# A change to a kernel

A Trainium2 kernel in Tile for eight cores. Each change is traced through the code before it is run; then its result is given, and at the end why.

## The inputs

From the reference program:

~~~python
kernel_name = 'mk_cond_resid_d2_seqx_r4_4d42ba'
~~~

The reference program's inputs, by name, type and shape, before any split over the cores:

~~~text
x: bfloat16 [32, 256, 256]
cond_1024: bfloat16 [32, 256]
L0_cond_base_up: bfloat16 [256, 256]
L0_cond_base_down: bfloat16 [256, 256]
L0_cond_ln_gamma: bfloat16 [256]
L0_cond_ln_beta: bfloat16 [256]
L0_cond_W1: bfloat16 [256, 256]
L0_cond_bias1: bfloat16 [256]
L0_cond_W2: bfloat16 [256, 8192]
L0_cond_bias2: bfloat16 [8192]
L1_cond_W: bfloat16 [256, 512]
L1_cond_b: bfloat16 [256]
L1_cond_alpha: bfloat16 [256]
~~~

## The kernel

This version passes the check below.

~~~python
import concourse.bass as bass
import concourse.tile as tile
from concourse import mybir
from concourse.masks import make_identity
from concourse.kernels.custom_comms.mesh import tile_mesh_allgather_device, tile_mesh_alltoall_device
from concourse.libnrt import PhysicalAddress, get_dma_mask_from_physical
from concourse.replica_groups import logical_to_physical_core_id
BF = mybir.dt.bfloat16
F32 = mybir.dt.float32
ACT = mybir.ActivationFunctionType
ALU = mybir.AluOpType
AX = mybir.AxisListType
CORES = ("core_a", "core_b", "hbm")
GROUP = [list(range(8))]
ALSO = {"j": "J", "l": "K", "P": "p", "E": "e", "M": "m", "R": "w", "c": "O", "C": "Q", "t": "r"}
ORDER = (
    "v-G1V-G0g1u-g0m1f1M0Z-s1B1Y-X-J1f0G2x1K1s0G3y1g2a1J0b1g3m2h1K0B0g1x0M3f2m1a0y0q1s2f1b0j2B2g0K2x2s1M0y2a2f3r1j1"
    "h0P1b2s3x1K1q0g2J3y1a1f0m2E1b1x3s0h2q2g1l3r0P0J0B3f2y3a3K0m1s2b3x0h1p2g3q1y0r2J2f1a0m3b0K2s1x2r1h3p1g0y2q3a2J1"
    "f3m0b2e0E2r3s3l1h0x1g2q0J3y1f0a1p3m2s0b1x3h2K3g1q2P0a3J0e1f2y3h1K0s2r0m1b3E3x0r2g3q1y0a0f1J2h3m3s1P2K2q3x2b0f3"
    "J1r1e0a2g0y2K1s3P1E2b2m0h0x1g2q0r3y1f0J3a1h2m2E1s0b1P3q2x3g1r0f2l3J0h1m1y3p0s2q1a3x0f1K0r2b3e3J2o1i1g3y0p2a0m3"
    "O1Q1b0e0h3g0x2S1h0K2q3m0a2f3y2q0f0E2b2s3o0i0R0P3g2j3t3h2O0Q0K3m2x3L1q2S0y3f2a3L2R2E3b3o2i2g3c2C2h3m3S2k2q3f3R1"
    "L0o3i3w3L3c3C3k3S3k1k0"
)
TOL_Z, TOL_MIN, TOL_MAX = 2.0 ** -10, 2.0 ** -6, 2.0 ** -4
SECANT = 0.85
def input_shard_spec():
    return {
        "x": (CORES, None, None),
        "L0_cond_W2": (None, CORES),
        "L0_cond_bias2": (CORES,),
    }
def kernel(tc, ins, outs):
    nc = tc.nc
    out = outs[0]
    pid = nc.sync.partition_id()
    from contextlib import ExitStack
    with ExitStack() as es:
        sb = es.enter_context(tc.sbuf_pool(name="sb", bufs=1))
        wk = es.enter_context(tc.sbuf_pool(name="wk", bufs=6))
        def tl(shape, dt, name):
            return sb.tile(shape, dt, name=name)
        def load(eng, name, shape, src, dt=BF):
            t = tl(shape, dt, name)
            eng.dma_start(out=t[:], in_=src)
            return t
        ident = tl([128, 128], BF, "ident")
        make_identity(nc, ident[:])
        mask = tl([32, 4], F32, "mask")
        warm = tl([1, 8], F32, "warm")
        nc.vector.memset(warm[:], 0.0)
        onerow = tl([1, 256], BF, "onerow")
        nc.vector.memset(onerow[:], 1.0)
        mhalf = tl([32, 1], F32, "mhalf")
        nc.vector.memset(mhalf[:], -0.5)
        hT = tl([128, 2, 32], BF, "hT")
        wsh = tl([128, 8, 32], BF, "wsh")
        wall = tl([128, 8, 32], BF, "wall")
        a1T = tl([32, 256], BF, "a1T")
        b2T = tl([32, 256], BF, "b2T")
        xT = tl([128, 2, 1024], BF, "xT")
        whT = tl([128, 2, 256], BF, "whT")
        wzT = tl([128, 2, 256], BF, "wzT")
        wuT = tl([128, 2, 256], BF, "wuT")
        leak = tl([128, 2], F32, "leak")
        nleak = tl([128, 2], F32, "nleak")
        leak0 = tl([128, 2], F32, "leak0")
        nleak0 = tl([128, 2], F32, "nleak0")
        dleak = tl([128, 2, 128], BF, "dleak")
        midT = tl([128, 2, 1024], BF, "midT")
        um = tl([32, 4, 256], BF, "um")
        vm = tl([32, 4, 256], BF, "vm")
        zT = tl([128, 4, 2, 256], BF, "zT")
        ident2 = tl([128, 128], BF, "ident2")
        nident = tl([128, 128], BF, "nident")
        H = [tl([128, 2, 258], BF, f"H{b}") for b in range(4)]
        psum = es.enter_context(tc.psum_pool(name="psum", bufs=4))
        def bank_a(shape, dt=F32):
            return psum.tile(shape, dt, name="A")
        def bank_b(shape, dt=F32):
            return psum.tile(shape, dt, name="B")
        def mm(*a, **k):
            nc.tensor.matmul(*a, skip_group_check=True, **k)
        def gate_z(p, b):
            for k in range(2):
                for o in range(2):
                    mm(p[:, o, :], wzT[:, k, o * 128:(o + 1) * 128], zT[:, b, k, :], start=o == 0 and k == 0, stop=o == 1 and k == 1)
        def gate_bias(p):
            for o in range(2):
                mm(p[:, o, :], brow[:, o * 128:(o + 1) * 128], onerow[:], start=False, stop=o == 1)
        EN = mybir.EngineType
        with tc.manual_schedule(engines={EN.PE, EN.SP, EN.Activation, EN.DVE, EN.Pool}):
            cond = load(nc.sync, "cond", [32, 256], ins["cond_1024"][:, :])
            vec = tl([128, 3, 2], BF, "vec")
            gam, bet, bi1 = (ins[k].rearrange("(p k) -> p k", k=2) for k in ("L0_cond_ln_gamma", "L0_cond_ln_beta", "L0_cond_bias1"))
            nc.sync.dma_start(out=vec[:, 0, :], in_=gam)
            nc.sync.dma_start(out=vec[:, 1, :], in_=bet)
            nc.sync.dma_start(out=vec[:, 2, :], in_=bi1)
            w1 = load(nc.sync, "w1", [128, 2, 256], ins["L0_cond_W1"].rearrange("(p k) i -> p k i", k=2))
            xt = tl([128, 8, 256], BF, "xt")
            xv = ins["x"].rearrange("b (h p) d -> p (b h) d", p=128)
            w2 = load(nc.sync, "w2", [128, 2, 1024], ins["L0_cond_W2"].rearrange("(p k) i -> p k i", k=2))
            nc.sync.dma_start(out=xt[:, 0:4, :], in_=xv[:, 0:4, :])
            bias2 = load(nc.sync, "bias2", [128, 8], ins["L0_cond_bias2"].rearrange("(p r) -> p r", r=8))
            wd = load(nc.sync, "wd", [128, 2, 256], ins["L0_cond_base_down"].rearrange("(k p) i -> p k i", p=128))
            wl = load(nc.sync, "wl", [128, 2, 512], ins["L1_cond_W"].rearrange("(k p) i -> p k i", p=128))
            h0 = load(nc.sync, "h0", [4, 256], ins["cond_1024"][bass.ds(pid * 4, 4), :])
            nc.sync.dma_start(out=xt[:, 4:8, :], in_=xv[:, 4:8, :])
            nc.scalar.activation(warm[:], warm[:], ACT.Gelu)
            zero = tl([128, 512], BF, "zero")
            nc.vector.memset(zero[:], 0.0)
            def keep_busy(n):
                t = bank_b([128, 512])
                for i in range(n):
                    nc.tensor.matmul(t[:], zero[:, 0:128], zero[:], start=True, stop=True)
            keep_busy(7)
            def tr(dst, srcs, eng):
                n = len(srcs) * 128
                t = bank_b([128, n], BF)
                for j, s in enumerate(srcs):
                    nc.tensor.transpose(t[:, j * 128:(j + 1) * 128], s, ident[:])
                eng(dst, t[:])
            vcopy, scopy = nc.vector.tensor_copy, nc.scalar.copy
            def x_pair(j):
                cs = slice(j * 512, (j + 1) * 512)
                for k in range(2):
                    tr(xT[:, k, cs], [xt[:, j * 4 + n, k * 128:(k + 1) * 128] for n in range(4)], (vcopy, scopy)[k])
            mid = {}
            def mid_base(j, l):
                mid[j, l] = bank_a([128, 512])
                for k in range(2):
                    mm(mid[j, l][:], wd[:, k, l * 128:(l + 1) * 128], xT[:, k, j * 512:(j + 1) * 512], start=k == 0, stop=False)
            def mid_end(j, l):
                mm(mid[j, l][:], b2T[:, l * 128:(l + 1) * 128], pair(um, j), start=False, stop=True)
                nc.scalar.activation(midT[:, l, j * 512:(j + 1) * 512], mid[j, l][:], ACT.Gelu)
            stat = wk.tile([32, 6], F32, name="stat")
            nc.vector.bn_stats(stat[:], cond[:])
            mv = wk.tile([32, 2], F32, name="mv")
            nc.vector.bn_aggr(mv[:], stat[:])
            vpe = wk.tile([32, 1], F32, name="vpe")
            nc.vector.tensor_scalar(vpe[:], mv[:, 1:2], 1e-5, None, op0=ALU.add)
            rstd = wk.tile([32, 1], F32, name="rstd")
            nc.gpsimd.tensor_tensor(rstd[:], vpe[:], mhalf[:], op=ALU.pow)
            nc.gpsimd.memset(mask[:], 1.0)
            nc.gpsimd.affine_select(out=mask[:], in_=mask[:], compare_op=ALU.is_ge, fill=0.0, base=0,
                                    pattern=[[-8, 4]], channel_multiplier=1)
            nc.gpsimd.affine_select(out=mask[:], in_=mask[:], compare_op=ALU.is_ge, fill=0.0, base=7,
                                    pattern=[[8, 4]], channel_multiplier=-1)
            for b in range(4):
                nc.gpsimd.memset(H[b][:], 0.0)
            cn = wk.tile([32, 256], BF, name="cn")
            nc.vector.tensor_scalar(cn[:], cond[:], mv[:, 0:1], rstd[:], op0=ALU.subtract, op1=ALU.mult)
            vecf = tl([128, 3, 2], F32, "vecf")
            nc.vector.tensor_copy(vecf[:, 0:2, :], vec[:, 0:2, :])
            cT = wk.tile([128, 2, 32], BF, name="cT")
            t = bank_b([128, 2, 32], BF)
            for k in range(2):
                nc.tensor.transpose(t[:, k, :], cn[:, k::2], ident[0:32, 0:32])
            keep_busy(1)
            for k in range(2):
                nc.vector.tensor_scalar(cT[:, k, :], t[:, k, :], vecf[:, 0, k:k + 1], vecf[:, 1, k:k + 1], op0=ALU.mult, op1=ALU.add)
            nc.vector.tensor_copy(vecf[:, 2, :], vec[:, 2, :])
            for i in range(2):
                t = bank_b([128, 32])
                for k in range(2):
                    nc.tensor.matmul(t[:], w1[:, k, i::2], cT[:, k, :], start=k == 0, stop=k == 1)
                nc.scalar.activation(hT[:, i, :], t[:], ACT.Gelu, bias=vecf[:, 2, i:i + 1])
            keep_busy(2)
            t = bank_b([128, 8, 32])
            w2v = w2[:].rearrange("p k (d r) -> p k d r", r=8)
            for r in range(8):
                for k in range(2):
                    nc.tensor.matmul(t[:, r, :], w2v[:, k, :, r], hT[:, k, :], start=k == 0, stop=k == 1)
            nc.vector.tensor_tensor(
                wsh[:].rearrange("p s (b r) -> p (s b) r", r=8), t[:].rearrange("p r b -> p b r"),
                bias2[:].unsqueeze(1).to_broadcast([128, 32, 8]), op=ALU.add)
            tile_mesh_alltoall_device(tc, wall[:], wsh[:], replica_groups=GROUP)
            nc.vector.tensor_scalar(ident2[:], ident[:], 2.0, None, op0=ALU.mult)
            nc.vector.tensor_scalar(nident[:], ident[:], -1.0, None, op0=ALU.mult)
            def rows(dst, s):
                t = bank_b([32, 256], BF)
                for k in range(2):
                    nc.tensor.transpose(t[:, k * 128:(k + 1) * 128], wall[:, 2 * s + k, :], ident[:])
                nc.vector.tensor_copy(dst[:], t[:])
            def low_rank_mm(s, src, j):
                ts = []
                for b in (2 * j, 2 * j + 1):
                    t = bank_b([32, 256])
                    for k in range(2):
                        nc.tensor.matmul(t[:], wall[:, 2 * s + k, :], src[:, k, b * 256:(b + 1) * 256], start=k == 0, stop=k == 1)
                    ts.append(t)
                return ts
            def low_rank_out(dst, ts, j, split):
                for q, t in enumerate(ts):
                    b = 2 * j + q
                    if split and q:
                        nc.scalar.activation(dst[:, b, :], t[:], ACT.Copy, scale=mask[:, b:b + 1])
                    else:
                        nc.vector.tensor_scalar(dst[:, b, :], t[:], mask[:, b:b + 1], None, op0=ALU.mult)
            def low_rank(dst, s, src, j, split):
                low_rank_out(dst, low_rank_mm(s, src, j), j, split)
            def pair(v, j):
                return v[:, 2 * j:2 * j + 2, :].rearrange("p b t -> p (b t)")
            def z_base(j, bank, split):
                cs = slice(j * 512, (j + 1) * 512)
                zp = []
                for l in range(2):
                    t = bank([128, 2, 256])
                    tf = t[:].rearrange("p b t -> p (b t)")
                    for k in range(2):
                        nc.tensor.matmul(tf, wuT[:, k, l * 128:(l + 1) * 128], midT[:, k, cs], start=k == 0, stop=False)
                    if l and split:
                        nc.tensor.matmul(tf, ident2[:], xT[:, l, cs], start=False, stop=False)
                    zp.append((t, tf))
                return zp
            def z_end(j, zp):
                for l in range(2):
                    nc.tensor.matmul(zp[l][1], a1T[:, l * 128:(l + 1) * 128], pair(vm, j), start=False, stop=True)
            def z_add(j, zp, l):
                nc.vector.scalar_tensor_tensor(zT[:, 2 * j:2 * j + 2, l, :], xT[:, l, j * 512:(j + 1) * 512].rearrange("p (b t) -> p b t", b=2),
                                               2.0, zp[l][0][:], op0=ALU.mult, op1=ALU.add)
            def z_copy(j, zp, l):
                nc.scalar.copy(zT[:, 2 * j:2 * j + 2, l, :], zp[l][0][:])
            x_pair(0)
            wu = load(nc.scalar, "wu", [128, 2, 256], ins["L0_cond_base_up"].rearrange("(k p) i -> p k i", p=128))
            alpha = load(nc.scalar, "alpha", [128, 2], ins["L1_cond_alpha"].rearrange("(k p) -> p k", p=128))
            brow = load(nc.scalar, "brow", [1, 256], ins["L1_cond_b"][:].unsqueeze(0))
            tr(wzT[:].rearrange("p k o -> p (k o)"), [wl[:, o, 256 + k * 128:256 + (k + 1) * 128] for k in range(2) for o in range(2)], vcopy)
            tr(whT[:].rearrange("p k o -> p (k o)"), [wl[:, o, k * 128:(k + 1) * 128] for k in range(2) for o in range(2)], scopy)
            mid_base(0, 0)
            mid_base(0, 1)
            x_pair(1)
            rows(b2T, 3)
            low_rank(um, 2, xT, 0, True)
            low_rank(um, 2, xT, 1, False)
            mid_end(0, 0)
            mid_end(0, 1)
            tr(wuT[:].rearrange("p k o -> p (k o)"), [wu[:, o, k * 128:(k + 1) * 128] for k in range(2) for o in range(2)], vcopy)
            mid_base(1, 0)
            mid_base(1, 1)
            mid_end(1, 0)
            mid_end(1, 1)
            rows(a1T, 0)
            low_rank(vm, 1, midT, 0, False)
            t = bank_b([128, 2, 4], BF)
            for k in range(2):
                nc.tensor.transpose(t[:, k, :], h0[:, k * 128:(k + 1) * 128], ident[0:4, 0:4])
            for b in range(4):
                nc.vector.tensor_copy(H[b][:, :, 1:2], t[:, :, b:b + 1])
            nc.gpsimd.tensor_scalar(leak[:], alpha[:], -1.0, 1.0, op0=ALU.mult, op1=ALU.add)
            nc.gpsimd.tensor_scalar(nleak[:], leak[:], -1.0, None, op0=ALU.mult)
            nc.gpsimd.tensor_scalar(leak0[:], leak[:], SECANT, None, op0=ALU.mult)
            nc.gpsimd.tensor_scalar(nleak0[:], leak[:], -SECANT, None, op0=ALU.mult)
            for k in range(2):
                nc.gpsimd.tensor_scalar(dleak[:, k, :], ident[:], leak[:, k:k + 1], None, op0=ALU.mult)
            z0 = z_base(0, bank_a, True)
            z_end(0, z0)
            z_add(0, z0, 0)
            nc.scalar.activation(warm[:], warm[:], ACT.Sigmoid)
            z_copy(0, z0, 1)
        obs = [tl([128, 512], BF, f"ob{b}") for b in range(4)]
        evs = [tl([128, 8, 512], BF, f"ev{b}") for b in range(4)]
        flag = tl([128, 4], BF, "flag")
        lim = tl([128, 4], F32, "lim")
        size = tl([128, 4], F32, "size")
        big = tl([128, 4], F32, "big")
        flags = tl([128, 8, 4], BF, "flags")
        ov = out.rearrange("(r b) (h p) d -> b p r h d", r=8, p=128)
        def flat(t):
            return t.rearrange("p k t -> p (k t)")
        if True:
            def gate_add(b, d):
                for k in range(2):
                    for o in range(2):
                        mm(P[b][:, o, 1:256], whT[:, k, o * 128:(o + 1) * 128], d[k], start=False, stop=o == 1 and k == 1)
            def evaluate(b, h, f=None):
                g = wk.tile([128, 2, 256], BF, name="g")
                nc.scalar.activation(g[:], P[b][:], ACT.Sigmoid)
                gz = wk.tile([128, 2, 256], BF, name="gz")
                nc.vector.tensor_tensor(gz[:], g[:], zT[:, b, :, :], op=ALU.mult)
                q = bank_b([128, 2, 256])
                for k in range(2):
                    mm(q[:, k, :], dleak[:, k, :], h[:, k, 1:257], start=k == 0, stop=False)
                mm(flat(q[:]), ident[:], flat(gz[:]), start=False, stop=True)
                if f is None:
                    f = wk.tile([128, 2, 256], BF, name="f")
                    f = f[:]
                nc.scalar.activation(f, q[:], ACT.Tanh)
                return f
            def residual(h, f):
                r = bank_b([128, 2, 256])
                mm(r[:], nident[:], h[:, :, 2:258], start=True, stop=False)
                mm(r[:], ident[:], f, start=False, stop=True)
                return r
            def newton(b, f, first=False):
                sq = wk.tile([128, 2, 256], BF, name="sq")
                nc.scalar.activation(sq[:], f, ACT.Square)
                J = wk.tile([128, 2, 256], BF, name="J")
                lk, nlk = (leak0, nleak0) if first else (leak, nleak)
                for k in range(2):
                    nc.gpsimd.tensor_scalar(J[:, k, :], sq[:, k, :], nlk[:, k:k + 1], lk[:, k:k + 1], op0=ALU.mult, op1=ALU.add)
                if first:
                    for k in range(2):
                        nc.vector.tensor_tensor_scan(H[b][:, k, 2:258], J[:, k, :], f[:, k, :], 0.0, op0=ALU.mult, op1=ALU.add)
                    return [H[b][:, k, 2:257] for k in range(2)]
                r = residual(H[b], f)
                d = wk.tile([128, 2, 256], BF, name="d")
                for k in range(2):
                    nc.vector.tensor_tensor_scan(d[:, k, :], J[:, k, :], r[:, k, :], 0.0, op0=ALU.mult, op1=ALU.add)
                nc.vector.tensor_tensor(H[b][:, :, 2:258], H[b][:, :, 2:258], d[:], op=ALU.add)
                return [d[:, k, 0:255] for k in range(2)]
            def rows_out(b, h, f):
                o_ps = bank_b([128, 256])
                for k in range(2):
                    mm(o_ps[:, k * 128:(k + 1) * 128], zT[:, b, k, h * 128:(h + 1) * 128], ident[:], start=k == 0, stop=False)
                for k in range(2):
                    mm(o_ps[:, k * 128:(k + 1) * 128], f(k, slice(h * 128, (h + 1) * 128)), ident[:], start=False, stop=k == 1)
                return o_ps
            def mean_abs(b):
                junk = wk.tile([128, 2, 256], BF, name="junk")
                nc.scalar.activation(junk[:], zT[:, b, :, :], ACT.Abs, accum_out=size[:, b:b + 1])
            def limits():
                nc.gpsimd.tensor_scalar(lim[:], size[:], TOL_Z / 512, TOL_MAX, op0=ALU.mult, op1=ALU.min)
                nc.gpsimd.tensor_scalar(lim[:], lim[:], TOL_MIN, None, op0=ALU.max)
            def peak_abs(b, r):
                nc.vector.tensor_reduce(big[:, b:b + 1], flat(r[:]), axis=AX.X, op=ALU.max, apply_absolute_value=True)
            def excess():
                nc.vector.tensor_tensor(flag[:], big[:], lim[:], op=ALU.subtract)
            def peak(b, h, f):
                r = wk.tile([128, 2, 256], BF, name="r")
                nc.vector.tensor_tensor(r[:], f, h[:, :, 2:258], op=ALU.subtract)
                peak_abs(b, r)
            def send(cc, b, n):
                for arm in tc.SwitchCoreId([mybir.EngineType.Pool, mybir.EngineType.SP], n=256):
                    me = arm.logical
                    rank = me % 8
                    node = arm.node_id_4
                    root = logical_to_physical_core_id(me - rank, node)
                    rpa = PhysicalAddress.from_phys(root, node_id=node)
                    if rank:
                        mask = get_dma_mask_from_physical(int(arm) % 128, root)
                        for h in range(2):
                            cs = slice(h * 256, (h + 1) * 256)
                            cc.remote_dma(evs[b][:, rank, cs], obs[b][:, cs], remote_sem=cc.sems[2 * b + h],
                                          pid=rpa.pnc, routing_id=rpa.rid, dma_engine_mask=mask)
                    else:
                        n_inc = sum(bin(get_dma_mask_from_physical(logical_to_physical_core_id(me + r, node), root)).count("1")
                                    for r in range(1, 8))
                        if n == 0:
                            cc.wait_entry_barrier(synchronizes=[e[:] for e in evs])
                        nc.sync.dma_start(out=ov[b, :, 0, :, :], in_=obs[b][:].rearrange("p (h d) -> p h d", h=2))
                        for h in range(2):
                            cs = slice(h * 256, (h + 1) * 256)
                            cc.wait_inc(cc.sems[2 * b + h], n_inc, acquire=[evs[b][:, :, cs]])
                            for r in (slice(1, 5), slice(5, 8)):
                                nc.sync.dma_start(out=ov[b, :, r, h, :], in_=evs[b][:, r, cs])
            first_it = dict(a=1, b=1, h=1, q=1, r=1, p=1, e=1, o=4, i=4, O=4, Q=4, S=4, w=4, k=4)
            count = {"S": 0}
            V = {}
            P = {}
            def new(name, b, it):
                t = V[name, b, it] = wk.tile([128, 2, 256], BF, name=name)
                return t
            def delta(b, it, k):
                if it == 0:
                    return H[b][:, k, 1:257]
                return V["d", b, it][:, k, 0:255]
            def step(kind, c):
                if c == "-":
                    if kind == "v":
                        V["v1"] = low_rank_mm(1, midT, 1)
                    elif kind == "u":
                        V["z1"] = z_base(1, bank_b, True)
                    elif kind == "V":
                        low_rank_out(vm, V["v1"], 1, False)
                    elif kind == "Z":
                        z_end(1, V["z1"])
                    elif kind == "Y":
                        z_add(1, V["z1"], 0)
                    else:
                        z_copy(1, V["z1"], 1)
                    return
                b = int(c)
                kind, moved = ALSO.get(kind, kind), kind in ALSO
                it = count[kind, b] = count.get((kind, b), first_it.get(kind, 0) - 1) + 1
                if kind == "B":
                    gate_bias(P[b])
                elif kind == "G":
                    P[b] = bank_a([128, 2, 256])
                    gate_z(P[b], b)
                elif kind in "ab":
                    k = "ab".index(kind)
                    for o in range(2):
                        mm(P[b][:, o, it > 1:256], whT[:, k, o * 128:(o + 1) * 128], delta(b, it - 1, k), start=False, stop=o == 1 and k == 1)
                elif kind == "g":
                    nc.scalar.activation(new("g", b, it)[:], P[b][:], ACT.Sigmoid)
                elif kind == "m":
                    (nc.gpsimd if moved else nc.vector).tensor_tensor(new("gz", b, it)[:], V["g", b, it][:], zT[:, b, :, :], op=ALU.mult)
                elif kind == "h":
                    q = V["q", b, it] = bank_b([128, 2, 256])
                    for k in range(2):
                        mm(q[:, k, :], dleak[:, k, :], H[b][:, k, 1:257], start=k == 0, stop=False)
                elif kind == "q":
                    mm(flat(V["q", b, it][:]), ident[:], flat(V["gz", b, it][:]), start=False, stop=True)
                elif kind == "f":
                    f = V["f", b, it] = new("f", b, it)[:]
                    nc.scalar.activation(f, V["q" if it else "gz", b, it][:], ACT.Tanh)
                elif kind == "s":
                    nc.scalar.activation(new("sq", b, it)[:], V["f", b, it], ACT.Square)
                elif kind in "JK":
                    J = new("J", b, it) if kind == "J" else V["J", b, it]
                    k = "JK".index(kind)
                    lk, nlk = (leak0, nleak0) if it == 0 else (leak, nleak)
                    (nc.vector if moved else nc.gpsimd).tensor_scalar(J[:, k, :], V["sq", b, it][:, k, :], nlk[:, k:k + 1], lk[:, k:k + 1], op0=ALU.mult, op1=ALU.add)
                elif kind == "r" and moved:
                    r = V["r0", b, it] = wk.tile([128, 256], BF, name="r0")
                    nc.vector.tensor_tensor(r[:], V["f", b, it][:, 0, :], H[b][:, 0, 2:258], op=ALU.subtract)
                elif kind == "r":
                    r = V["r0", b, it] = bank_b([128, 256])
                    mm(r[:], nident[:], H[b][:, 0, 2:258], start=True, stop=False)
                    mm(r[:], ident[:], V["f", b, it][:, 0, :], start=False, stop=True)
                elif kind == "p":
                    r = V["r1", b, it] = wk.tile([128, 256], BF, name="r1")
                    (nc.vector if moved else nc.gpsimd).tensor_tensor(r[:], V["f", b, it][:, 1, :], H[b][:, 1, 2:258], op=ALU.subtract)
                elif kind in "xy":
                    k = "xy".index(kind)
                    if it == 0:
                        nc.vector.tensor_tensor_scan(H[b][:, k, 2:258], V["J", b, it][:, k, :], V["f", b, it][:, k, :], 0.0, op0=ALU.mult, op1=ALU.add)
                    else:
                        if ("d", b, it) not in V:
                            new("d", b, it)
                        nc.vector.tensor_tensor_scan(V["d", b, it][:, k, :], V["J", b, it][:, k, :], V[f"r{k}", b, it][:], 0.0, op0=ALU.mult, op1=ALU.add)
                elif kind == "e":
                    (nc.gpsimd if moved else nc.vector).tensor_tensor(H[b][:, :, 2:258], H[b][:, :, 2:258], V["d", b, it][:], op=ALU.add)
                elif kind in "oi":
                    V[kind, b] = rows_out(b, "oi".index(kind), lambda k, sl: V["f", b, it][:, k, sl])
                elif kind in "OQ":
                    h = "OQ".index(kind)
                    (nc.vector.tensor_copy if moved else nc.scalar.copy)(obs[b][:, h * 256:(h + 1) * 256], V["oi"[h], b][:])
                elif kind == "S":
                    send(cc, b, count["S"])
                    count["S"] += 1
                elif kind == "w":
                    (nc.vector if moved else nc.gpsimd).tensor_tensor(new("w", b, it)[:], V["f", b, it], H[b][:, :, 2:258], op=ALU.subtract)
                elif kind == "k":
                    peak_abs(b, V["w", b, it])
                elif kind == "L":
                    mean_abs(b)
            with tc.collective(replica_groups=GROUP, shared_outs=[e[:] for e in evs] + [flags[:]], sems=9) as cc:
                with tc.manual_schedule(engines={EN.PE, EN.Activation, EN.DVE, EN.Pool}):
                    for i in range(0, len(ORDER), 2):
                        step(ORDER[i], ORDER[i + 1])
                    limits()
                    excess()
                cc.remote_dma_broadcast_einops(flags[:], flag[:], remote_sem=cc.sems[8], repeat="R p f -> S p R f")
                cc.wait_inc(cc.sems[8], 16, acquire=[flags[:]])
            def over(src, name):
                m = wk.tile([128, 1], BF, name=name + "m")
                nc.vector.tensor_reduce(m[:], src, axis=AX.X, op=ALU.max)
                t = bank_b([1, 128], BF)
                nc.tensor.transpose(t[:], m[:], ident[:])
                bad = wk.tile([1, 128], F32, name=name + "b")
                nc.vector.tensor_scalar(bad[:], t[:], 0.0, None, op0=ALU.is_le)
                v = wk.tile([1, 1], mybir.dt.int32, name=name)
                nc.vector.tensor_reduce(v[:], bad[:], axis=AX.X, op=ALU.min)
                return nc.values_load(v[:], min_val=0, max_val=1)
            with tc.If(over(flags[:].rearrange("p r f -> p (r f)"), "any") < 1):
                with tc.For_i(0, 8, 1):
                    for b in range(4):
                        gate_add(b, newton(b, evaluate(b, H[b])))
                for b in range(4):
                    peak(b, H[b], evaluate(b, H[b]))
                excess()
                with tc.If(over(flag[:], "own") < 1):
                    hs = tl([128, 2, 4], BF, "hs")
                    for b in range(4):
                        nc.vector.tensor_copy(hs[:, :, b:b + 1], H[b][:, :, 1:2])
                    with tc.For_i(0, 256, 1) as t:
                        p = bank_b([128, 2, 4])
                        for o in range(2):
                            os_ = slice(o * 128, (o + 1) * 128)
                            nc.tensor.matmul(p[:, o, :], brow[:, os_], onerow[:, 0:4], start=True, stop=False)
                            for k in range(2):
                                nc.tensor.matmul(p[:, o, :], whT[:, k, os_], hs[:, k, :], start=False, stop=False)
                            for k in range(2):
                                nc.tensor.matmul(p[:, o, :], wzT[:, k, os_], zT[:, :, k, bass.ds(t, 1)].rearrange("p b o -> p (b o)"), start=False, stop=k == 1)
                        g = wk.tile([128, 2, 4], F32, name="gs")
                        u = wk.tile([128, 2, 4], F32, name="us")
                        for o in range(2):
                            nc.scalar.activation(g[:, o, :], p[:, o, :], ACT.Sigmoid)
                            nc.vector.tensor_tensor(g[:, o, :], g[:, o, :], zT[:, :, o, bass.ds(t, 1)].rearrange("p b o -> p (b o)"), op=ALU.mult)
                            nc.vector.tensor_scalar(u[:, o, :], hs[:, o, :], leak[:, o:o + 1], None, op0=ALU.mult)
                        nc.vector.tensor_tensor(u[:], u[:], g[:], op=ALU.add)
                        nc.scalar.activation(hs[:], u[:], ACT.Tanh)
                        for b in range(4):
                            nc.vector.tensor_copy(H[b][:, :, bass.ds(t + 2, 1)], hs[:, :, b:b + 1])
                for b in range(4):
                    for h in range(2):
                        o_ps = rows_out(b, h, lambda k, sl: H[b][:, k, slice(sl.start + 2, sl.stop + 2)])
                        nc.scalar.copy(obs[b][:, h * 256:(h + 1) * 256], o_ps[:])
                    tile_mesh_allgather_device(tc, evs[b][:], obs[b][:], "R P F -> S P R F", replica_groups=GROUP)
                    for h in range(2):
                        nc.sync.dma_start(out=ov[b, :, :, h, :], in_=evs[b][:, :, h * 256:(h + 1) * 256])
~~~

## The check

Each version is built for the chip and then run in the instruction-level simulator with its race detector on. The run must end, and the outputs must be finite and agree with the reference within bounds. A version can fail by a data race, a semaphore race, a deadlock, NaN or inf, wrong values, a read of memory that it has not written, or a refusal by the build. The simulator fills memory that was never written with NaN and refuses most reads of bytes that still belong to an earlier tile. Tile gives a tile its slot at its first write; tiles of one tag take their slots in the order in which the code first writes them, while other ready work may be reordered; a deadlock over slots is found when the kernel is built.

## Change 1, to the kernel above

~~~diff
--- before.py
+++ after.py
@@ -14,12 +14,12 @@
 GROUP = [list(range(8))]
 ALSO = {"j": "J", "l": "K", "P": "p", "E": "e", "M": "m", "R": "w", "c": "O", "C": "Q", "t": "r"}
 ORDER = (
-    "v-G1V-G0g1u-g0m1f1M0Z-s1B1Y-X-J1f0G2x1K1s0G3y1g2a1J0b1g3m2h1K0B0g1x0M3f2m1a0y0q1s2f1b0j2B2g0K2x2s1M0y2a2f3r1j1"
-    "h0P1b2s3x1K1q0g2J3y1a1f0m2E1b1x3s0h2q2g1l3r0P0J0B3f2y3a3K0m1s2b3x0h1p2g3q1y0r2J2f1a0m3b0K2s1x2r1h3p1g0y2q3a2J1"
-    "f3m0b2e0E2r3s3l1h0x1g2q0J3y1f0a1p3m2s0b1x3h2K3g1q2P0a3J0e1f2y3h1K0s2r0m1b3E3x0r2g3q1y0a0f1J2h3m3s1P2K2q3x2b0f3"
-    "J1r1e0a2g0y2K1s3P1E2b2m0h0x1g2q0r3y1f0J3a1h2m2E1s0b1P3q2x3g1r0f2l3J0h1m1y3p0s2q1a3x0f1K0r2b3e3J2o1i1g3y0p2a0m3"
-    "O1Q1b0e0h3g0x2S1h0K2q3m0a2f3y2q0f0E2b2s3o0i0R0P3g2j3t3h2O0Q0K3m2x3L1q2S0y3f2a3L2R2E3b3o2i2g3c2C2h3m3S2k2q3f3R1"
-    "L0o3i3w3L3c3C3k3S3k1k0"
+    "v-G1V-G0g1u-g0m1f1M0Z-s1B1Y-X-J1f0G3x1K1s0G2y1g3a1j0b1g2K0m3B0g1x0M2f3m1a0y0B3s3f2b0j3h0K3g0x3h1q1s2y3a3f1B2J2"
+    "m0b3P1s1q0K2x2r1g3J1y2a2f0K1m3b2s0x1h3p0q3g2y1r0J0f3a1m2b1E1x0s3h2q2g1l0r3P3J3f2y0h1a0K3m1s2b0x3q1g0J2e0a3f1y3"
+    "r2K2s1x2E3b3h0j1g3r1m0P2K1q0x1h3p1f0y2a1a2s0p0y1b2m3g2E1b1e2q3g1j0r0m2f3K0m1h1x0s3p3q1r3y0f1h2J3q2a0P1s1K3x3b0"
+    "E0g0j1a3y3r1f2m0b3E3s2l1h0x1q0g3r2y1f0J2a1h3m3p2s0b1e1q3g1x2K2h1f3r0J0m1y2s3q1K0a2P0f1b2x0E2r3g2i1y0o1p3a0j3O1"
+    "m2b0Q1h2e0S1g0q2x3h0K3f2m0a3y3s2q0P2f0E3b3j2t2g3l2o0i0c0L0h3m3S0Q0x2q3y2f3a2L2R3E2b2o3R1g2i3c3L3R0S3h2m2Q3k0L1"
+    "q2f2k3o2R2i2c2k1Q2S2k2"
 )
 TOL_Z, TOL_MIN, TOL_MAX = 2.0 ** -10, 2.0 ** -6, 2.0 ** -4
 SECANT = 0.85
~~~

### Trace

1. The diff has one hunk, the string `ORDER`. It permutes the two-character steps for `step(kind, c)` and swaps some capital or lowercase forms, which changes an engine through `ALSO`. No tile, tag, shape, semaphore or helper changes. Places touched by order: PSUM tags A and B (4 slots each), the `wk` tags (6 slots), `H`, `obs`, and the `send` semaphores.

2. Chain b=1. The string gives G1 g1 m1 f1 s1 B1 J1 x1 K1 y1 a1 b1, then g1 m1 h1 q1 f1 with it=1. Does it run out of iterations? f1 counts 0 to 4. Trip 1 goes P1 s1 r1 J1 K1 x1 y1 a1 b1 E1, before h1 of trip 2. Trip 3 goes P1 s1 j1 r1 l1 x1 y1 a1 b1 e1. In trips 1 to 3 each `x` has J half 0 and r0, and each `y` has K and r1. The keys resolve.

3. Chain b=0. `B0` precedes `a0`, and `y0` precedes `b0` and `h0` of trip 1. In trip 1, `e0` comes before `h0` of trip 2. In trip 3, r0 J0 K0 P0 x0 y0 a0 b0 e0 precede g0 h0 m0 q0 f0 with it=4. Sound.

4. Chains 2 and 3. `G3` and `G2` follow `Y-` and `X-`, so `zT` for b=2,3 is written. For b=2, trip 3 reads s2 P2 j2 t2 l2 x2 y2 a2 E2 b2, where `t2` puts r0 in SBUF. For b=3, trip 3 reads s3 r3 p3 j3 x3 K3 a3 y3 E3 b3. `x3` before `K3` needs only J half 0. Both reach f with it=4.

5. Do the four B slots close into a cycle? An `h` bank is freed by `f`, an `r` bank by `x`, an `o` bank by O, and an `i` bank by Q. Early: h0, h1, f1, r1, f0, x1 leaves at most two live. Middle: h0, r1, x1, h3, f0, r0, f3. Late: r3, i1, o1 are live together, three banks, and O1 and Q1 come before h2. Then i0 is live while h3 is allocated, two banks. Each reader comes in the string before its slot is needed again, so no cycle forms.

6. Does a `wk` ring of six fail? The longest-held `f` is f1 of it=4, read by `R1`. After it only f2(3), f0(4) and f3(4) are allocated before `R1`. That fits in six.

7. The output steps. `send` reads all of `obs[b]`: rank 0 by `in_=obs[b][:].rearrange("p (h d) -> p h d", h=2)`, other ranks by `obs[b][:, cs]` for h=0 and 1. Writers are O for columns 0 to 255 and Q for 256 to 511. For b=1: O1, Q1, S1. Both halves are there.

8. For b=0 the string has `o0i0c0L0h3m3S0Q0`. `c0` is O moved to the vector engine and writes `obs[0][:, 0:256]`. `S0` then issues the send, and `Q0` writes `obs[0][:, 256:512]` only afterwards. Is there another earlier writer of that half? The `ob0` tile has its own name in `sb`, and its other writers sit in the fallback under `tc.If`, later. There is none. The old string had `O0Q0` before `S0`.

9. Can dependency tracking repair this? Dependencies follow the traced order, so Q0 is a later write that must follow the reads, not a producer for them. The send copies columns 256 to 511 unwritten.

10. For b=3, `c3L3R0S3h2m2Q3` repeats the fault: S3 precedes Q3. For b=2, c2, Q2, S2 is sound.

11. What are those bytes? `ob0` shares no bytes with an earlier tile, since its `sb` name is unique and lives throughout. Never-written memory is filled with NaN. Rank 0's DMA writes it to `ov[0, :, 0, 1, :]`, and the other ranks place it in `evs[0]` for `out`. The flags come from `big` and `lim`, not from `obs`, so the fallback is not triggered by this and does not overwrite it.

12. Forecast: the math chains and banks hold, but S0 and S3 send halves that Q0 and Q3 have yet to write, on every schedule. The visible result is NaN in the output; the cause is a read of unwritten bytes, so a refusal at that read is the nearest alternative.

Verdict before the run: it produces NaN or inf (chance of passing: 3 in 100).

### Result

The version read memory that it had not written, or went out of bounds.

~~~text
concourse.bass_interp.WorkerFailure: Worker process crashed during simulation: 2 (exit code 1), 4 (exit code 1), 6 (exit code 1), 8 (exit code 1)
Worker 2 raised RuntimeError: Attempt to read data for sbuf tensor ob0_367 (id: 55) accessed memory that's uninitialized
(The other workers' errors are in this exception's `raised`, and on stderr.)
~~~

## Trying a fix

Step 8 found it. `ob0_367` in Worker 2's message is `obs[0]`, whose columns 256 to 511 `S0` sends before `Q0` writes them. Step 10's twin, `S3` before `Q3`, is mended too. Each send moves behind its copy, leaving the compute order untouched.

~~~diff
--- before.py
+++ after.py
@@ -19,5 +19,5 @@
     "r2K2s1x2E3b3h0j1g3r1m0P2K1q0x1h3p1f0y2a1a2s0p0y1b2m3g2E1b1e2q3g1j0r0m2f3K0m1h1x0s3p3q1r3y0f1h2J3q2a0P1s1K3x3b0"
     "E0g0j1a3y3r1f2m0b3E3s2l1h0x1q0g3r2y1f0J2a1h3m3p2s0b1e1q3g1x2K2h1f3r0J0m1y2s3q1K0a2P0f1b2x0E2r3g2i1y0o1p3a0j3O1"
-    "m2b0Q1h2e0S1g0q2x3h0K3f2m0a3y3s2q0P2f0E3b3j2t2g3l2o0i0c0L0h3m3S0Q0x2q3y2f3a2L2R3E2b2o3R1g2i3c3L3R0S3h2m2Q3k0L1"
+    "m2b0Q1h2e0S1g0q2x3h0K3f2m0a3y3s2q0P2f0E3b3j2t2g3l2o0i0c0L0h3m3Q0S0x2q3y2f3a2L2R3E2b2o3R1g2i3c3L3R0h2m2Q3S3k0L1"
     "q2f2k3o2R2i2c2k1Q2S2k2"
 )
~~~

Now `c0` and `Q0` precede `S0`, and `c3` and `Q3` precede `S3`; the sends for 1 and 2 already followed both copies. No other step changes its place relative to the rest, so counts, slots and the arithmetic stay. The send order remains 1, 0, 3, 2 on all cores. The remaining risk is a fault in the reordered Newton chains that the early stop hid; a recount of keys and B banks finds none. Chance of passing: 93 in 100.

The patched version passed the check.

The patched version passes in the simulator; it was not run on a chip. The patch cures the fault at both sends and adds only order that the data needs. It gives up tracing the `S0` and `S3` sends ahead of their second copies, and keeps the rest of the permutation. `Q3` could instead have moved ahead of `S3`, before `h2m2`. The two moves were run together, so the run proves neither alone.

## Why change 1 failed

By the checker's rule, this send's read of bytes not yet written is refused. Tile takes its dependencies from the traced order, so a copy traced after a send cannot supply its bytes. Before the change, `O0Q0` and `c3C3` stood ahead of their sends.

A chip would be harmed too (not run): columns 256 to 511 of `obs[0]` and `obs[3]` would be sent toward `out` as leftover SBUF contents.

The trace in hindsight. The cause was right, but the named outcome was not: NaN was forecast, and the simulator refused the read, which step 12 had named as the nearest alternative. Step 8 decided it. Step 10 found the same fault at `S3` by the code; the printed message names only `ob0_367`. Step 12 is false at "The visible result is NaN in the output": the run stopped at the read, so no outputs were compared, and the NaN that step 11 has the DMAs write to `out` is not written where the read is refused. Recounts of points in steps 2, 5 and 6 hold: f1 counts 0 to 4, three B banks are live late (r3, i1, o1), and three later f tiles precede `R1`. The patched version's pass supports the iteration and bank checks in the simulator.

To carry over. When a step-order string is permuted, check for each send, half by half, that every part of the source buffer that it reads is written by a step that stands before it.
